# A change to a kernel

A Trainium2 kernel in raw Bass. Each change is traced through the code before it is run; then its result is given, and at the end why.

## The inputs

From the reference program:

~~~python
kernel_name = 'mk_cond_seq_d1_seqx_r2_fb3a59'
~~~

The reference program's inputs, by name, type and shape:

~~~text
x: float32 [4, 1024, 512]
cond_1024: float32 [4, 512]
mask_BxS_bk1: bool [4, 1024]
L0_cond_qkv_w: float32 [1536, 512]
L0_cond_qkv_b: float32 [1536]
L0_cond_proj_w: float32 [512, 512]
L0_cond_proj_b: float32 [512]
L0_cond_fc1_w: float32 [2048, 512]
L0_cond_fc1_b: float32 [2048]
L0_cond_fc2_w: float32 [512, 2048]
L0_cond_fc2_b: float32 [512]
L0_cond_ada_w: float32 [3072, 512]
L0_cond_ada_b: float32 [3072]
~~~

## The kernel

This version passes the check below. Parts that the changes do not touch are left out, as marked.

~~~python
from contextlib import ExitStack
import concourse.bass as bass
from concourse import mybir
F32 = mybir.dt.float32
F32R = mybir.dt.float32r
U8 = mybir.dt.uint8
ALU = mybir.AluOpType
ACT = mybir.ActivationFunctionType
AX_X = mybir.AxisListType.X
B, S, C = 4, 1024, 512
HEADS, HD, HIDDEN = 16, 32, 2048
EPS = 1e-6
P = 128
KT = C // P
TT = S // P
G = C // P
HG = HEADS // G
JT = HIDDEN // G // P
N = 512
HALVES = S // N
TILES = HG * TT
STACK = 3 * HD
MASK_ROW = STACK
# ... lines 24 to 37 left out
EARLY = HG - 1
# ... lines 39 to 43 left out
KEY_ORDER = [(0, 0), (0, 1), (0, 2), (1, 0), (1, 1), (0, 3), (1, 2), (1, 3)] + [(kt, h) for kt in range(2, TT) for h in range(HG)]
LAST_STORES = ((0, 4), (4, 6), (6, 7), (7, 8))
def known(index, value):
    return isinstance(index, int) and index == value
def fillers(n, with_mlp):
    if with_mlp:
        values = [("v", half, k) for half in range(HALVES) for k in range(KT)]
        paired = [("fc2", tt, term) for terms in ((0, 1), (2,)) for tt in range(2) for term in terms]
        slots = list(enumerate(values + paired + [("fc2", tt, term) for tt in range(2, TT - 2) for term in range(3)]))
        slots += [(27, ("fc2", TT - 2, 0)), (29, ("fc2", TT - 1, 0))]
        slots += [(TILES + 2 * i + term - 1, ("fc2", TT - 2 + i, term)) for i in range(2) for term in (1, 2)]
    elif n == G - 1:
        slots = [(4 * (c * KT + f), ("ada", 3 + c, f)) for c in range(2) for f in range(KT)]
        slots += [(t, ("v", half, k)) for half in range(HALVES) for k, t in enumerate(((5, 6, 7, 9), (17, 18, 19, 21))[half])]
        slots += [(t, ("proj", tt, 0)) for tt, t in enumerate((1, 3, 11, 13, 15, 23, 25, 27))]
    else:
        groups = [(what, half) for what in ("q", "k", "v") for half in range(HALVES)]
        pieces = []
        for index, (what, half) in enumerate(groups):
            pieces += [(what, half, k) for k in range(KT)]
# ... lines 64 to 70 stand in the diff
        at.setdefault(t, []).append((what, i, part))
        due[(what, i)] = t + 1
    return at, {t: [u for u in due if due[u] == t] for t in due.values()}
def tail_half(n, what, i):
    if n is None:
        return i % 2
    if n == G - 1:
        return 0 if what == "ada" else 1
    return (i + 1) % 2 if what == "proj" and i < 6 else i % 2
def held_earlier(n, what, i):
    order = []
    for units in (fillers(n, False)[0][t] for t in sorted(fillers(n, False)[0])):
        order += [(w, j) for w, j, part in units if part == 0]
    same = [u for u in order[:order.index((what, i))] if tail_half(n, *u) == tail_half(n, what, i)]
# ... lines 85 to 103 left out
def weighed_after(j):
# ... lines 105 to 107 left out
    return (0, 0) if j == HG * 2 - 1 else None
def keys_through(kt):
    return 1 + max(j for j, (k, h) in enumerate(KEY_ORDER) if k == kt)
def block_kernel(nc, x, cond_t, mask, wqkv, wproj, wfc1, wfc2, proj_b, fc2_b, ada_wt, ada_bt, ada_bg, out):
    x1_dram = nc.dram_tensor("x1_dram", (B, S, C), F32, kind="Internal").ap()
    gate_dram = nc.dram_tensor("gate_dram", (B, 2 * C), F32, kind="Internal").ap()
    bias_dram = nc.dram_tensor("bias_dram", (B, C), F32, kind="Internal").ap()
    with ExitStack() as ctx:
        def sb(name, shape, dt=F32):
            return ctx.enter_context(nc.sbuf_tensor(name, shape, dt))
        def sem(name):
            return ctx.enter_context(nc.semaphore(name))
# ... lines 120 to 122 left out
        x_next = sb("x_next", [P, TT, C])
        mlp_acc = sb("mlp_acc", [P, TT, C])
        h1_hi = sb("h1_hi", [P, KT, S], F32R)
        h1_lo = sb("h1_lo", [P, KT, S], F32R)
        k_st = sb("k_st", [P, HG, S], F32R)
        v_tok = sb("v_tok", [P, TT, P])
        mask_u8 = sb("mask_u8", [P, S], U8)
        ident = sb("ident", [P, P])
        head_sel = sb("head_sel", [2 * HG, P], F32R)
# ... lines 132 to 136 left out
        head_ones = max_rows[0:2 * HG, :]
        mod_all = sb("mod_all", [P, B, NMOD])
        mod = sb("mod", [P, NMOD])
        eps_col = sb("eps_col", [P, 1])
        table_warm = sb("table_warm", [P, 1])
# ... lines 142 to 155 left out
        (h2_hi, h2_lo), (ada_w,), (alt_q, alt_k) = in_turn(
            [("h2_hi", [P, KT, S], F32R), ("h2_lo", [P, KT, S], F32R)],
            [("ada_w", [P, 4, KT, C], F32)],
            [("alt_q", [P, HG, S], F32R), ("alt_k", [P, HG, S], F32R)],
        )
        ctx.enter_context(nc.sbuf_tensor("h2_region", [P, 2 * KT * S], F32))
        big = in_turn(
            [(f"u_{part}{j}", [P, S], F32R)
             for part, j in (("lo", 1), ("lo", 2), ("lo", 3), ("hi", 1), ("lo", 0), ("hi", 2), ("hi", 3), ("hi", 0))],
            [("probs", [P, 2 * HG, S], F32)],
            [("qf", [P, S], F32), ("q_lo", [P, S], F32R), ("k_hi", [P, S], F32R), ("q_hi", [P, S], F32R),
             ("u_lo0_room", [P, S], F32), ("kf", [P, S], F32), ("k_lo", [P, S], F32R)],
        )
        (u_lo1, u_lo2, u_lo3, u_hi1, u_lo0, u_hi2, u_hi3, u_hi0), (probs,), (qf, q_lo, k_hi, q_hi, _, kf, k_lo) = big
        u_hi, u_lo = (u_hi0, u_hi1, u_hi2, u_hi3), (u_lo0, u_lo1, u_lo2, u_lo3)
        ctx.enter_context(nc.sbuf_tensor("big_region", [P, 2 * HG * S], F32))
        (w_hi,), (den_bc, den_row) = in_turn(
            [("w_hi", [P, FC1_W], F32R)],
            [("den_bc", [P, S], F32), ("den_row", [2 * HG, S], F32R)],
# ... lines 175 to 184 left out
        (q_st,), (w2_hi, w2_lo), (_, w2_in) = in_turn(
            [("q_st", [P, HG, S], F32R)],
# ... lines 187 to 189 left out
        ctx.enter_context(nc.sbuf_tensor("q_region", [P, HG * S], F32))
        v_ch = sb("v_ch", [P, S])
        (attn_ch,), (gate1, row2) = in_turn(
            [("attn_ch", [P, S], F32)],
            [("gate1", [P, C], F32), ("row2", [P, C], F32)],
        )
        ctx.enter_context(nc.sbuf_tensor("attn_region", [P, S], F32))
        pair = [ctx.enter_context(nc.psum_tensor(f"pair{i}", [P, S], F32)) for i in range(3)]
        tail = ctx.enter_context(nc.psum_tensor("tail", [P, S], F32))
        consts_ready = sem("consts_ready")
        ident_zero = sem("ident_zero")
        stacks_primed = sem("stacks_primed")
        alt_primed = sem("alt_primed")
        small_loaded = sem("small_loaded")
        ada_loaded = [sem(f"ada_loaded{i}") for i in range(6)]
        silu_step = sem("silu_step")
        silu_exp = sem("silu_exp")
        silu_ready = sem("silu_ready")
        ada_done = sem("ada_done")
# ... lines 209 to 214 stand in the diff
        mask_spread = sem("mask_spread")
        mod_ready = [sem("mod1_ready"), sem("mod2_ready")]
        acc_loaded = sem("acc_loaded")
        var_ready = [sem("var1_ready"), sem("var2_ready")]
        std_ready = [sem("std1_ready"), sem("std2_ready")]
        norm_ready = [sem("norm1_ready"), sem("norm2_ready")]
        norm_t = [sem("norm1_t"), sem("norm2_t")]
        even_out = [sem("even1_out"), sem("even2_out")]
        odd_out = [sem("odd1_out"), sem("odd2_out")]
        norm_step = sem("norm1_step")
# ... lines 225 to 245 left out
        qk_w_ready = sem("qk_w_ready")
# ... lines 247 to 250 left out
        k_full_ready = sem("k_full_ready")
        q_hi_ready = sem("q_hi_ready")
        k_hi_ready = sem("k_hi_ready")
# ... lines 254 to 256 left out
        v_ch_ready = sem("v_ch_ready")
        v_t = sem("v_t")
        v_ready = sem("v_ready")
        q_loaded = [sem(f"q_stack_loaded{h}") for h in range(HG)]
        k_loaded = [sem(f"k_stack_loaded{h}") for h in range(HG)]
# ... lines 262 to 266 left out
        stat_ready = sem("stat_ready")
# ... lines 268 to 292 left out
        def row_block(dram, b):
            return dram[bass.ds(b, 1)].rearrange("o (t p) c -> p (o t) c", p=P)
        ada_late = mlp_acc[:, :, :].rearrange("p (i k) c -> p i k c", i=2)
        def ada(i):
            return ada_late[:, i - 3] if i in (3, 4) else ada_w[:, {0: 0, 1: 1, 2: 2, 5: 3}[i]]
# ... lines 298 to 316 left out
        def place(units, what, i):
            return pair[units.index((what, i)) % 3]
# ... lines 319 to 328 left out
                step(b * G, 0, b * G - G, b, ln2=b - 1)
                with eng.Fori(1, G - 1) as g:
                    step(b * G + g, g, b * G + g - G, b)
                step(b * G + G - 1, G - 1, b * G - 1, b, ln1=ln1, fin=b - 1)
            for b in range(1, B - 1):
                batch(b, b + 1)
            batch(B - 1, None)
        @block.sync
        def _(sp):
            sp.dma_start(cond[:, :], cond_t).then_inc(small_loaded, 16)
# ... lines 339 to 349 stand in the diff
                sp.dma_start(st[part * HD:(part + 1) * HD, h, :].bitcast(F32),
                             src[h * HD:(h + 1) * HD, :].bitcast(F32)).then_inc(loaded[h], 16)
            def stack_q(n):
                sp.wait_ge(q_hi_ready, n + 1)
                for part in (0, 1):
                    for h in range(HG):
                        stack_rows(q_hi, stacks(n)[0], part, h, q_loaded)
# ... lines 357 to 365 stand in the diff
                        sp.wait_ge(k_lo_ready, n + 1)
                    stack_rows(k_lo, stacks(n)[1], 1, h, k_loaded)
            def load_fc2(m, g):
                for c in range(JT):
                    sp.wait_ge(fc1_full, JT * HALVES * m + JT + c + 1)
                    sp.dma_start(w_in[:, c * C:(c + 1) * C], at(wfc2, g)[:, c * C:(c + 1) * C]).then_inc(chunk_loaded[c], 16)
            def load_fc1(m, g):
                sp.wait_ge(fc2_full, TT * m)
                sp.dma_start(w_in[:, :], at(wfc1, g)).then_inc(raw_loaded, 16)
            def load_gate(b):
                sp.dma_start(gate1[:, :], gate_dram[bass.ds(b, 1), 0:C].broadcast_to((P, C))).then_inc(gate1_loaded, 16)
            def load_bias(b):
                sp.dma_start(row2[:, :], bias_dram[bass.ds(b, 1), :].broadcast_to((P, C))).then_inc(bias_loaded, 16)
# ... lines 379 to 381 left out
            def load_wqkv(n):
                sp.wait_ge(v_ch_ready, HALVES * n)
                sp.dma_start(qkv_in[:, :], at(wqkv, n % G)).then_inc(wqkv_loaded, 16)
            def late_rows_and_denominators(n):
                for late, heads in ((0, slice(0, EARLY)), (1, slice(EARLY, HG))):
                    sp.wait_ge(stat_t_ready, 3 * n + late + 1)
                    sp.dma_start(stacks(n)[0][MAX_ROW:MAX_ROW + 2, heads, :].bitcast(F32).rearrange("r h (t j) -> r (h t) j", j=P),
                                 max_rows[turns[late][2], :]).then_inc(rows_loaded[late], 16)
                sp.wait_ge(stat_t_ready, 3 * n + 3)
                sp.dma_start(den_row[:, :].bitcast(F32).rearrange("h (t j) -> h t j", j=P),
                             den_rows[0:2 * TILES, :]).then_inc(den_loaded, 16)
# ... lines 393 to 400 stand in the diff
                    sp.dma_start(x_next[:, :, :], row_block(x, 1)).then_inc(x_loaded, 16)
                    for i in (3, 4):
                        sp.dma_start(ada(i), ada_wt[i]).then_inc(ada_loaded[i], 16)
                    sp.dma_start(w_proj[:, :], at(wproj, 0)).then_inc(wproj_loaded, 16)
                    sp.wait_ge(ada_done, 4)
                    sp.wait_ge(mask_rows, 2)
                    sp.dma_start(alt_k[STACK:STACK + 3, :, :].bitcast(F32), k_st[STACK:STACK + 3, :, :].bitcast(F32)).then_inc(alt_primed, 16)
                    sp.dma_start(alt_q[MASK_ROW:MASK_ROW + 1, :, :].bitcast(F32), q_st[MASK_ROW:MASK_ROW + 1, :, :].bitcast(F32)).then_inc(alt_primed, 16)
                    sp.wait_ge(gates_ready, 3)
                    sp.dma_start(gate_dram, gate_rows[:, :]).then_inc(gates_stored, 16)
# ... lines 411 to 414 left out
                if n < G - 1:
                    stack_q(n + 1)
                    stack_k(n + 1)
                else:
                    sp.wait_ge(k_full_ready, HALVES * (n + 1))
                    sp.dma_start(mask_u8[:, :], mask[ln1:ln1 + 1].broadcast_to((P, S))).then_inc(mask_loaded, 16)
                late_rows_and_denominators(n)
                if n < G - 1:
                    load_wqkv(n + 2)
# ... lines 424 to 426 left out
                if n == G - 1:
                    load_fc1(0, 0)
                    sp.wait_ge(ada_done, 6)
                    sp.dma_start(mlp_acc[:, :, :], fc2_b.broadcast_to((P, TT, C))).then_inc(mlp_acc_loaded, 16)
            def step(n, g, m, b, ln1=None, ln2=None, fin=None):
# ... lines 432 to 434 left out
                last_batch = known(b, B - 1)
                stack_q(n)
                if ln2 is not None:
                    sp.wait_ge(proj_added, TT * G * b)
                    sp.dma_start(row_block(x1_dram, ln2), attn_acc[:, :, :]).then_inc(x1_stored, 16)
                stack_k(n)
                if ln1 is not None:
                    sp.dma_start(mask_u8[:, :], mask[bass.ds(ln1, 1)].broadcast_to((P, S))).then_inc(mask_loaded, 16)
                if not (last_batch and known(g, G - 1)):
                    sp.wait_ge(v_ch_ready, HALVES * (n + 1))
# ... lines 445 to 447 left out
                if ln2 is not None:
                    load_bias(b)
                    sp.wait_ge(mask_rows, 2 * (b + 1))
                    for st in (k_st, q_st):
                        sp.dma_start(st[MASK_ROW:MASK_ROW + 1, 1:HG, :].bitcast(F32),
                                     st[MASK_ROW:MASK_ROW + 1, 0:1, :].broadcast_to((1, HG - 1, S)).bitcast(F32)).then_inc(mask_spread, 16)
                load_fc2(m, g)
                if ln2 is not None:
                    sp.wait_ge(x1_stored, 16 * b)
                    sp.dma_start(attn_acc[:, :, :], row_block(x, b)).then_inc(acc_loaded, 16)
# ... lines 458 to 460 left out
                if fin is not None:
                    sp.dma_start(x_next[:, :, :], row_block(x1_dram, fin)).then_inc(x1_again, 16)
                    sp.dma_start(row2[:, :], gate_dram[bass.ds(fin, 1), C:2 * C].broadcast_to((P, C))).then_inc(x1_again, 16)
                late_rows_and_denominators(n)
                load_fc1(m + 1, g + 1 if not known(g, G - 1) else 0)
                if ln2 is not None and not last_batch:
                    sp.wait_ge(even_low[1], TT // 2 * b)
                    sp.wait_ge(odd_low[1], TT // 2 * b)
                    sp.dma_start(x_next[:, :, :], row_block(x, b + 1)).then_inc(x_loaded, 16)
                if fin is not None:
                    sp.wait_ge(final_ready, b)
                    sp.dma_start(row_block(out, fin), mlp_acc[:, :, :]).then_inc(out_stored, 16)
                    sp.wait_ge(out_stored, 16 * b)
                    sp.dma_start(mlp_acc[:, :, :], fc2_b.broadcast_to((P, TT, C))).then_inc(mlp_acc_loaded, 16)
# ... lines 475 to 480 left out
            sp.dma_start(spare_row, gate_dram[B - 1:B, C:2 * C].broadcast_to((P, C))).then_inc(x1_again, 16)
# ... lines 482 to 487 left out
            for first, end in LAST_STORES:
                sp.wait_ge(final_ready, B - 1 + end)
                sp.dma_start(row_block(out, B - 1)[:, first:end, :], mlp_acc[:, first:end, :]).then_inc(out_stored, 16)
# ... lines 491 to 502 left out
        def _(pool):
            nc.gpsimd.memset(ident[:, :], 0.0).then_inc(ident_zero, 1)
            nc.gpsimd.memset(head_ones[:, :], 0.0).then_inc(ident_zero, 1)
            nc.gpsimd.memset(eps_col[:, :], EPS).then_inc(ident_zero, 1)
# ... lines 507 to 510 left out
            nc.gpsimd.affine_select(out=sel, in_=sel, compare_op=ALU.not_equal, fill=1.0,
                                    base=0, pattern=[[-1, HG], [0, HD]], channel_multiplier=1).then_inc(ident_zero, 1)
            pool.wait_ge(ident_zero, 4)
            nc.gpsimd.affine_select(out=sel, in_=sel, compare_op=ALU.not_equal, fill=1.0,
                                    base=-HG, pattern=[[-1, HG], [0, HD]], channel_multiplier=1).then_inc(ident_zero, 1)
# ... lines 516 to 529 left out
            def norm_low(which, b, tiles):
                for t in tiles:
                    pool.wait_ge(even_split[which], TT // 2 * b + t // 2 + 1)
                    cols = slice(t * P, (t + 1) * P)
                    nc.gpsimd.tensor_tensor(lows[which][:, :, cols], x_next[:, t, :].rearrange("p (k c) -> p k c", c=P),
# ... lines 535 to 538 left out
            def qk_weights_low(n):
                pool.wait_ge(qk_w_hi_ready, n + 1)
                qkv_low(0)
                qkv_low(1).then_inc(qk_w_ready, 1)
            def v_weights_low(n):
                pool.wait_ge(v_w_hi_ready, n + 1)
                qkv_low(2).then_inc(v_w_ready, 1)
            def q_low(n):
                pool.wait_ge(q_hi_ready, n + 1)
                nc.gpsimd.tensor_tensor(q_lo[:, :], qf[:, :], q_hi[:, :].bitcast(F32), ALU.subtract).then_inc(q_lo_ready, 1)
            def k_low(n):
# ... lines 550 to 555 stand in the diff
                    done = nc.gpsimd.tensor_tensor(attn_acc[:, t, :], attn_acc[:, t, :], row2[:, :], ALU.add)
                done.then_inc(acc_ready, 1)
            def gate_projection(n, b):
                pool.wait_ge(wproj_loaded, 16 * (n + 1))
                pool.wait_ge(gate1_loaded, 16 * (n + 1))
                nc.gpsimd.tensor_tensor(w_proj[:, :], w_proj[:, :], gate1[:, :], ALU.mult).then_inc(wproj_gated, 1)
            def finish(b):
                pool.wait_ge(x1_again, 32 * b)
                pool.wait_ge(fc2_added, TT * G * b)
                for t in range(TT):
                    done = nc.gpsimd.tensor_tensor(mlp_acc[:, t, :], mlp_acc[:, t, :], row2[:, :], ALU.mult)
                done.then_inc(mlp_gated, 1)
                pool.wait_ge(mlp_gated, b)
                for t in range(TT):
                    done = nc.gpsimd.tensor_tensor(mlp_acc[:, t, :], mlp_acc[:, t, :], x_next[:, t, :], ALU.add)
                done.then_inc(final_ready, 1)
            def step(n, g, m, b, ln1=None, ln2=None, fin=None):
                more = not (known(b, B - 1) and known(g, G - 1))
                if m is not None or known(n, 0):
                    q_low(n)
                    if ln2 is not None:
                        norm_low(1, ln2, range(0, TT // 2, 2))
                    k_low(n)
                if known(n, 0):
# ... lines 580 to 585 stand in the diff
                    pool.wait_ge(k_full_ready, HALVES * (n + 2))
                    nc.gpsimd.tensor_copy(k_hi[:, :], kf[:, :]).then_inc(k_hi_ready, 1)
                    k_low(n + 1)
                if ln2 is not None:
                    norm_low(1, ln2, range(TT // 2, TT, 2))
                if ln1 is not None:
                    norm_low(0, ln1, range(0, TT // 2, 2))
                if m is not None and more:
                    v_weights_low(n + 1)
                if ln1 is not None:
# ... lines 596 to 598 left out
                if known(g, 0):
# ... lines 600 to 610 left out
                elif known(g, G - 1):
# ... lines 612 to 624 left out
        def norm_evacuate(eng_is_act, which, b, t):
            for k in range(KT):
                src, o = norm_place(which, t)
                src = src[:, o + k * P:o + (k + 1) * P]
                dst = x_next[:, t, k * P:(k + 1) * P] if eng_is_act else src
# ... lines 630 to 637 left out
        def _(act):
            act.wait_ge(small_loaded, 64)
            nc.scalar.activation(silu[:, :], cond[:, :], ACT.Exp, scale=-1.0).then_inc(silu_exp, 1)
            def standard_deviation(which, b, part=None):
                ts = token_tiles(part)
                act.wait_ge(var_ready[which], b + 1 if part is None else 2 * b + part + 1)
                nc.scalar.activation(std[:, ts], mean_var[:, ts, 1], ACT.Sqrt, bias=eps_col[:, 0:1]).then_inc(std_ready[which], 1)
            def v_out(n, half, place):
                act.wait_ge(v_full, HALVES * n + half + 1)
                nc.scalar.activation(v_ch[:, half * N:(half + 1) * N], tail_place(place), ACT.Identity,
                                     bias=qkv_in[:, QKV_W + 2:QKV_W + 3]).then_inc(v_ch_ready, 1)
            def normalize2(b, m):
                act.wait_ge(w_ready, 2 * JT * m + JT)
                nc.scalar.activation(table_warm[:, :], eps_col[:, 0:1], ACT.Sqrt)
                for part in range(2):
                    standard_deviation(1, b, part)
                    act.wait_ge(norm2_shift, 2 * b + part + 1)
                    for t in range(TT)[token_tiles(part)]:
                        nc.scalar.activation(x_next[:, t, :], attn_acc[:, t, :], ACT.Identity, bias=shift[:, t:t + 1],
# ... lines 657 to 659 left out
            def even_high(which, b, tiles):
                for t in tiles:
                    evacuate(which, b, t)
                    act.wait_ge(even_out[which], TT // 2 * b + t // 2 + 1)
                    nc.scalar.activation(highs[which][:, :, t * P:(t + 1) * P],
                                         x_next[:, t, :].rearrange("p (k c) -> p k c", c=P), ACT.Copy).then_inc(even_split[which], 1)
            def gelus(m, alone=False, more=False, n=None, ln1=None, mask_b=None):
                for i in range(JT * HALVES):
                    j, half = i % JT, i // JT
                    act.wait_ge(fc1_full, JT * HALVES * m + i + 1)
                    if i == 1 and not alone:
                        for h in range(HG):
                            act.wait_ge(q_loaded[h], 16 * 3 * (n + 1))
                    if i == 2 and not alone:
                        act.wait_ge(k_lo_ready, n + 1)
                    if i == 3 and not alone:
                        for h in range(HG):
                            act.wait_ge(k_loaded[h], 16 * 3 * (n + 1))
# ... lines 678 to 684 left out
                    if more and i == V_SPLIT_AFTER:
                        v_weights_high(n + 1)
# ... lines 687 to 691 left out
            def v_weights_high(n):
                act.wait_ge(wqkv_loaded, 16 * (n + 1))
                nc.scalar.activation(qkv_hi[:, 2 * N:3 * N], qkv_in[:, 2 * N:3 * N], ACT.Copy).then_inc(v_w_hi_ready, 1)
# ... lines 695 to 699 left out
            def mask_rows_of_head(b, h):
                act.wait_ge(mask_loaded, 16 * (b + 1))
                row = mask_u8[MASK_ROW:MASK_ROW + 1, :]
                nc.scalar.activation(k_st[MASK_ROW:MASK_ROW + 1, h, :], row, ACT.Copy, scale=NEG, bias=-NEG)
                nc.scalar.activation(q_st[MASK_ROW:MASK_ROW + 1, h, :], row, ACT.Copy).then_inc(mask_rows, 2)
# ... lines 705 to 707 left out
                act.wait_ge(chunk_loaded[c], 16 * (m + 1))
                nc.scalar.activation(hi[:, cols], raw[:, cols], ACT.Copy).then_inc(w_hi_ready, 1)
            def evacuate(which, b, t):
                if t == 0:
                    act.wait_ge(mod_ready[which], 2 * b + 2 if which else b + 1)
                act.wait_ge(norm_t[which], TT * b + t + 1)
                norm_evacuate(True, which, b, t)
            def set_mask_rows(b):
                act.wait_ge(mask_loaded, 16 * (b + 1))
                act.wait_ge(stacks_primed, 1)
# ... lines 718 to 726 stand in the diff
                    q_high(0)
                    k_high(0)
                    for half in range(HALVES):
                        v_out(0, half, half)
                    return
                if n == 1:
                    standard_deviation(0, 1)
                act.wait_ge(v_t, n + 1)
                nc.scalar.activation(v_tok[:, :, :].rearrange("p t c -> p (t c)"), pair[V_PAIR][:, :], ACT.Copy).then_inc(v_ready, 1)
                if ln1 is not None:
# ... lines 737 to 743 left out
            def step(n, g, m, b, ln1=None, ln2=None, fin=None):
                if m is None:
                    lone_start(n, ln1)
                else:
# ... lines 748 to 757 left out
                    gelus(m, False, not (known(b, B - 1) and known(g, G - 1)), n, ln1, b if ln2 is not None else None)
                more = not (known(b, B - 1) and known(g, G - 1))
                due = fillers(n, m is not None)[1]
                units = query_units() + key_units()
                def moved_out(t):
                    for what, half in due.get(t, ()):
                        if what == "v" and more:
                            if known(n, 0) and half == 0:
                                act.wait_ge(gates_stored, 32)
                            v_out(n + 1, half, tail_half(None if m is not None else n, what, half))
# ... lines 768 to 778 left out
                if m is None and n < G - 1:
                    for h in range(HG):
                        act.wait_ge(q_loaded[h], 16 * 3 * (n + 2))
                        act.wait_ge(k_loaded[h], 16 * 3 * (n + 2))
                for j, (kt, h) in enumerate(KEY_ORDER):
# ... lines 784 to 788 left out
                    nc.scalar.activation(probs[:, (kt % 2) * HG + h, :], place(units, "key", j)[:, :], ACT.Exp).then_inc(exp_done, 1)
# ... lines 790 to 801 left out
        def _(dve):
# ... lines 803 to 822 left out
            def gate_row(row):
                nc.vector.tensor_tensor(gate_rows[:, row * C:(row + 1) * C], tail_place(row)[0:B, :],
                                        gate_bias[:, row * C:(row + 1) * C], ALU.add).then_inc(gates_ready, 1)
            def gated_bias_row():
                dve.wait_ge(gates_ready, 1)
                nc.vector.tensor_tensor(gate_bias[:, 0:C], gate_rows[:, 0:C], row2[0:B, :], ALU.mult).then_inc(gates_ready, 1)
            def pick_mod(which, b, part=None):
                if not known(b, 0):
                    dve.wait_ge(even_out[which], TT // 2 * b)
                vecs = slice(2 * KT * which, 2 * KT * (which + 1))
                if part is not None:
# ... lines 834 to 841 stand in the diff
                for t in range(TT):
                    last = nc.vector.bn_aggr(mean_var[:, t, :], bn6[:, t, :])
                last.then_inc(var_ready[0], 1)
            def normalize1(b):
                dve.wait_ge(std_ready[0], b + 1)
                nc.vector.reciprocal(rstd[:, :], std[:, :]).then_inc(norm_step, 1)
                dve.wait_ge(norm_step, 3 * b + 2)
                nc.vector.scalar_tensor_tensor(out=shift[:, :], in0=mean_var[:, :, 0], scalar=-1.0, in1=rstd[:, :],
                                               op0=ALU.mult, op1=ALU.mult).then_inc(norm_step, 1)
                dve.wait_ge(norm_step, 3 * b + 3)
                for t in range(TT):
                    nc.vector.tensor_scalar(x_next[:, t, :], x_next[:, t, :], rstd[:, t:t + 1], shift[:, t:t + 1],
                                            ALU.mult, ALU.add).then_inc(norm_ready[0], 1)
            def add_and_variance2(n, b, part):
# ... lines 856 to 858 left out
                for i, t in enumerate(ts):
# ... lines 860 to 899 left out
            def qk_weights_high(n):
                dve.wait_ge(wqkv_loaded, 16 * n + 16)
                nc.vector.tensor_scalar(qkv_in[:, 0:N], qkv_in[:, 0:N], SCALE, None, ALU.mult)
                nc.vector.tensor_scalar(qkv_in[:, QKV_W:QKV_W + 1], qkv_in[:, QKV_W:QKV_W + 1], SCALE, None, ALU.mult).then_inc(wq_scaled, 1)
                nc.vector.tensor_copy(qkv_hi[:, N:2 * N], qkv_in[:, N:2 * N])
                dve.wait_ge(wq_scaled, n + 1)
                nc.vector.tensor_copy(qkv_hi[:, 0:N], qkv_in[:, 0:N]).then_inc(qk_w_hi_ready, 1)
            def v_weights_high(n):
                nc.vector.tensor_copy(qkv_hi[:, 2 * N:3 * N], qkv_in[:, 2 * N:3 * N]).then_inc(v_w_hi_ready, 1)
            variance1(0)
            normalize1(0)
            qk_weights_high(0)
            v_weights_high(0)
            dve.wait_ge(ada_done, 2)
# ... lines 914 to 947 left out
            def mask_half(n, i, half, src):
                dst, ready = ((qf, q_full_ready), (kf, k_full_ready))[i]
                cols = slice(half * N, (half + 1) * N)
                dve.wait_ge(qkv_full, 2 * HALVES * n + HALVES * i + half + 1)
                nc.vector.scalar_tensor_tensor(out=dst[:, cols], in0=src,
                                               scalar=qkv_in[:, QKV_W + i:QKV_W + i + 1], in1=mask_u8[:, cols],
                                               op0=ALU.add, op1=ALU.mult).then_inc(ready, 1)
            def mask_q_or_k(n, i):
                for half in range(HALVES):
                    mask_half(n, i, half, pair[(Q_PAIR, K_PAIR)[i]][:, half * N:(half + 1) * N])
            def step(n, g, m, b, ln1=None, ln2=None, fin=None):
                if known(n, 0):
                    mask_q_or_k(n, 0)
# ... lines 961 to 973 stand in the diff
                    odd_high(0, ln1, (1, 3))
                    odd_high(0, ln1, (5, 7))
                if m is not None:
                    if ln2 is not None:
                        dve.wait_ge(mask_loaded, 16 * (b + 1))
                    mask_q_or_k(n, 0)
                    if ln2 is not None:
                        last_projection_and_norm2(n - 1, ln2)
                    if ln1 is not None:
                        pick_mod(0, ln1)
# ... lines 984 to 991 left out
                    if not known(g, 0):
# ... lines 993 to 1003 left out
                more = not (known(b, B - 1) and known(g, G - 1))
                due = fillers(n, m is not None)[1]
                units = query_units() + key_units()
                def max_split(i, first, end):
# ... lines 1008 to 1012 left out
                    nc.vector.tensor_tensor(max_cols[:, low], neg_max[:, first:end], max_cols[:, high], ALU.subtract).then_inc(stat_ready, 1)
                def turned_out(i):
                    _, rows, which = turns[i]
                    if i == 0:
                        dve.wait_ge(consts_ready, 2)
                        if not known(n, 0):
                            dve.wait_ge(den_loaded, 16 * n)
                    if i == 2:
                        dve.wait_ge(rows_loaded[0], 16 * (n + 1))
                        dve.wait_ge(rows_loaded[1], 16 * (n + 1))
                    dve.wait_ge(stat_turned, 3 * n + i + 1)
                    nc.vector.tensor_copy(rows[which, :], place(units, "turn", i)[which, 0:P]).then_inc(stat_t_ready, 1)
                def filled(t):
                    for what, i in due.get(t, ()):
                        if what == "fc2":
# ... lines 1028 to 1039 stand in the diff
                        u_last_low(m)
                    filled(t)
                    dve.wait_ge(score_full, TILES * n + t + 1)
                    nc.vector.tensor_reduce(neg_max[:, t:t + 1], place(units, "score", t)[:, :], AX_X, ALU.max,
                                            negate=True).then_inc(neg_max_ready, 1)
                    if t == EARLY_TILES - 1:
                        max_split(0, 0, EARLY_TILES)
                    if t == TURN0_AFTER + 1:
                        turned_out(0)
                max_split(1, EARLY_TILES, TILES)
                turned_out(1)
# ... lines 1051 to 1057 left out
                nc.vector.tensor_tensor(den_cols[:, TILES:2 * TILES], inv_den[:, :], den_cols[:, 0:TILES],
                                        ALU.subtract).then_inc(stat_ready, 1)
# ... lines 1060 to 1064 left out
                if m is None and n < G - 1:
                    qk_weights_high(n + 2)
                    v_weights_high(n + 2)
                elif m is not None and more:
                    qk_weights_high(n + 1)
                if known(n, 0) or ln2 is not None and not known(b, B - 1):
                    variance1(b + 1)
                if known(n, 1):
# ... lines 1073 to 1075 left out
                if known(g, 0):
# ... lines 1077 to 1102 left out
        def _(pe):
            pe.wait_ge(silu_ready, 1)
            sl = silu[:, :].rearrange("p (k b) -> p k b", b=B)
            def modulate_column(i, f):
                if f == 0:
                    pe.wait_ge(ada_loaded[i], 16)
                col = ((i if i < 2 else i - 1) * KT + f) * B
                for k in range(KT):
                    last = nc.tensor.matmul(tail[:, col:col + B], ada(i)[:, k, f * P:(f + 1) * P], sl[:, k, :],
                                            start=k == 0, stop=k == KT - 1)
                if f == KT - 1:
                    last.then_inc(ada_done, 1)
            def modulate_row(i, k, half):
                if k == 0:
                    pe.wait_ge(ada_loaded[i], 16)
                last = nc.tensor.matmul(tail_place(half)[0:B, :], sl[:, k, :], ada(i)[:, k, :], start=k == 0, stop=k == KT - 1)
                if k == KT - 1:
                    last.then_inc(ada_done, 1)
            def transpose_tile(which, b, t):
                src = x_next
# ... lines 1123 to 1130 left out
            def fc1(m, i, h2_lo_at=None):
# ... lines 1132 to 1137 left out
                for a, (w, h) in enumerate(((w_lo, h2_hi), (w_hi, h2_hi), (w_hi, h2_lo))):
# ... lines 1139 to 1157 left out
            def three_terms(dst, i, half, k):
                cols = slice((i * KT + k) * P, (i * KT + k + 1) * P)
                w_low = qkv_lo[:, cols]
                for a, (w, h) in enumerate(((w_low, h1_hi), (qkv_hi[:, cols], h1_hi), (qkv_hi[:, cols], h1_lo))):
# ... lines 1162 to 1174 left out
            def fc2_term(tt, term, u, w, half, alone=False):
# ... lines 1176 to 1180 left out
                elif term == 0 and tt == TT - 1 and not alone:
# ... lines 1182 to 1215 left out
            pe.wait_ge(qk_w_ready, 1)
            pe.wait_ge(even_low[0], TT // 4)
            pe.wait_ge(odd_low[0], TT // 4)
            def step(n, g, m, b, ln1=None, ln2=None, fin=None):
                if known(n, 0):
# ... lines 1221 to 1223 left out
                if m is not None or known(n, 0):
# ... lines 1225 to 1228 left out
                if m is not None or known(n, 0):
                    query_or_key(K_PAIR, 0)
                    if ln2 is None:
                        query_or_key(K_PAIR, 1)
                if known(n, 0):
                    for half in range(HALVES):
                        for k in range(KT):
                            v_piece(0, half, k, half)
                pe.wait_ge(v_ch_ready, HALVES * (n + 1))
                if ln2 is not None:
                    pe.wait_ge(proj_added, TT * n)
# ... lines 1240 to 1249 stand in the diff
                    for tt in range(TT):
                        if tt == 2:
                            pe.wait_ge(v_ready, n + 1)
                        if tt >= 4:
                            pe.wait_ge(proj_added, TT * n - TT + tt - 3)
                        project(n - 1, (tt,))
                if ln2 is not None:
                    pe.wait_ge(q_full_ready, HALVES * (n + 1))
                    for t in range(TT // 2):
                        transpose_tile(1, ln2, t)
# ... lines 1260 to 1282 left out
                elif ln1 is not None:
# ... lines 1284 to 1289 left out
                pe.wait_ge(mask_rows, 2 * (b + 1))
                if ln2 is not None:
                    pe.wait_ge(mask_spread, 32 * b)
                pe.wait_ge(q_full_ready, HALVES * (n + 1))
                pe.wait_ge(k_full_ready, HALVES * (n + 1))
                if m is not None:
                    pe.wait_ge(v_ready, n + 1)
                more = not (known(b, B - 1) and known(g, G - 1))
                at = fillers(n, m is not None)[0]
                if m is not None and not known(g, 0):
                    pe.wait_ge(proj_added, TT * n)
# ... lines 1301 to 1308 stand in the diff
                        if kt == 0:
                            if m is not None:
                                pe.wait_ge(fc2_added, TT * (m + 1))
                            elif n > 0:
                                pe.wait_ge(proj_added, TT * n)
                            pe.wait_ge(v_ch_ready, HALVES * (n + 2) if more else HALVES * (n + 1))
                        pe.wait_ge(exp_done, 2 * TILES * n + TILES + keys_through(kt))
                    for h in range(HG):
                        last = nc.tensor.matmul(tail[h * HD:(h + 1) * HD, half * N:(half + 1) * N],
                                                v_tok[:, kt, h * HD:(h + 1) * HD],
                                                probs[:, (kt % 2) * HG + h, half * N:(half + 1) * N],
                                                start=kt == 0, stop=kt == TT - 1)
                    last.then_inc(probs_used, 1)
                def free_half(what, i):
                    earlier, j = held_earlier(n, what, i) or (None, None)
# ... lines 1324 to 1330 stand in the diff
                        pe.wait_ge((q_full_ready, k_full_ready)[earlier == "k"], HALVES * (n + 1) + j + 1)
                    elif earlier == "v":
                        pe.wait_ge(v_ch_ready, HALVES * (n + 1) + j + 1)
                def fill(t):
                    for what, i, part in at.get(t, ()):
                        half = tail_half(None if m is not None else n, what, i)
                        if m is None and part == 0:
                            free_half(what, i)
                        if what == "fc2":
                            if i < 2 and part == 0 and more:
                                pe.wait_ge(v_ch_ready, HALVES * (n + 1) + i + 1)
                            fc2_piece(m, i, part)
                        elif what == "proj":
# ... lines 1344 to 1350 stand in the diff
                        elif more:
                            if m is not None and part == 0:
                                pe.wait_ge(u_ready, JT * HALVES * (m + 1) - 1 + i)
                            if ln1 is not None and part == 0:
                                pe.wait_ge(even_low[0], TT // 2 * ln1 + TT // 4 * (i + 1))
                                pe.wait_ge(odd_low[0], TT // 2 * ln1 + TT // 4 * (i + 1))
                            v_piece(n + 1, i, part, half)
                for p, (what, i) in enumerate(units):
                    if p >= 3:
                        before, prev = units[p - 3]
                        if before == "score":
                            pe.wait_ge(exp_done, 2 * TILES * n + prev + 1)
                        elif before == "key":
                            pe.wait_ge(exp_done, 2 * TILES * n + TILES + prev + 1)
                        elif before == "turn":
# ... lines 1366 to 1377 left out
                    if what == "score":
                        h, qt = i // TT, i % TT
                        if qt == 0:
                            pe.wait_ge(q_loaded[h], 16 * 3 * (n + 1))
                            pe.wait_ge(k_loaded[h], 16 * 3 * (n + 1))
# ... lines 1383 to 1387 left out
                    elif what == "turn":
                        pe.wait_ge(stat_ready, 3 * n + i + 1)
                        nc.tensor.transpose(dst[:, 0:P], turns[i][0][:, :], ident[:, :]).then_inc(stat_turned, 1)
                    elif what == "key":
# ... lines 1392 to 1409 left out
                if more and (m is not None or n == G - 1):
                    pe.wait_ge(qk_w_ready, n + 2)
# ... lines 1412 to 1438 left out
def kernel(x, cond_1024, mask_BxS_bk1, L0_cond_qkv_w, L0_cond_qkv_b, L0_cond_proj_w, L0_cond_proj_b,
# ... lines 1440 to 1452 left out
    ada = np.asarray(L0_cond_ada_w).reshape(6, C, KT, P).transpose(0, 3, 2, 1)
    ada_b = np.asarray(L0_cond_ada_b).reshape(6, KT, P)
    arrays = {
        "x": rows(x),
        "cond_t": rows(np.asarray(cond_1024).reshape(B, KT, P).transpose(2, 1, 0).reshape(P, KT * B)),
        "mask": rows(mask_BxS_bk1),
# ... lines 1459 to 1464 left out
        "ada_wt": rows(ada),
# ... lines 1466 to 1470 left out
    out = nc.dram_tensor("out_x", (B, S, C), F32, kind="ExternalOutput").ap()
# ... lines 1472 to 1474 left out
~~~

## The check

Each version is built for the chip and then run in the instruction-level simulator with its race detector on. The run must end, and the outputs must be finite and agree with the reference within bounds. A version can fail by a data race, a semaphore race, a deadlock, NaN or inf, wrong values, a read of memory that it has not written, or a refusal by the build. The simulator fills memory that was never written with NaN and refuses most reads of bytes that still belong to an earlier tile.

## Change 1, to the kernel above

~~~diff
--- before.py
+++ after.py
@@ -64,7 +64,10 @@
             if n:
                 pieces.insert(len(pieces) - 2, ("proj", index, 0))
         slots = list(enumerate(pieces))
-        if n:
+        if n == 0:
+            slots = [(HALVES * KT - 2 + t, piece) for t, piece in slots]
+            slots += [(half * KT + k, ("row", half, k)) for half in range(HALVES) for k in range(KT)]
+        else:
             slots += [(TILES + 2 * (tt - len(groups)), ("proj", tt, 0)) for tt in range(len(groups), TT)]
     at, due = {}, {}
     for t, (what, i, part) in sorted(slots):
@@ -209,6 +212,7 @@
         gates_ready = sem("gates_ready")
         mod_step = sem("mod_step")
         gates_stored = sem("gates_stored")
+        x_first = sem("x_first")
         x_loaded = sem("x_loaded")
         mask_loaded = sem("mask_loaded")
         mask_rows = sem("mask_rows")
@@ -339,11 +343,12 @@
             sp.dma_start(ada_bias[:, :], ada_bt).then_inc(small_loaded, 16)
             sp.dma_start(gate_bias[:, :], ada_bg.broadcast_to((B, 2 * C))).then_inc(small_loaded, 16)
             sp.dma_start(row2[0:B, :], proj_b[0].broadcast_to((B, C))).then_inc(small_loaded, 16)
-            sp.dma_start(x_next[:, :, :], row_block(x, 0)).then_inc(x_loaded, 16)
             sp.dma_start(ada(0), ada_wt[0]).then_inc(ada_loaded[0], 16)
+            sp.dma_start(mask_u8[:, :], mask[0:1].broadcast_to((P, S))).then_inc(mask_loaded, 16)
+            sp.dma_start(x_next[:, 0:TT // 2, :], row_block(x, 0)[:, 0:TT // 2, :]).then_inc(x_first, 16)
+            sp.dma_start(x_next[:, TT // 2:TT, :], row_block(x, 0)[:, TT // 2:TT, :]).then_inc(x_loaded, 16)
+            sp.dma_start(ada(1), ada_wt[1]).then_inc(ada_loaded[1], 16)
             sp.dma_start(qkv_in[:, :], at(wqkv, 0)).then_inc(wqkv_loaded, 16)
-            sp.dma_start(ada(1), ada_wt[1]).then_inc(ada_loaded[1], 16)
-            sp.dma_start(mask_u8[:, :], mask[0:1].broadcast_to((P, S))).then_inc(mask_loaded, 16)
             for i in (2, 5):
                 sp.dma_start(ada(i), ada_wt[i]).then_inc(ada_loaded[i], 16)
             def stack_rows(src, st, part, h, loaded):
@@ -357,9 +362,11 @@
                 sp.wait_ge(q_lo_ready, n + 1)
                 for h in range(HG):
                     stack_rows(q_lo, stacks(n)[0], 2, h, q_loaded)
-            def stack_k(n):
+            def stack_k(n, weights=None):
                 sp.wait_ge(k_hi_ready, n + 1)
                 for h in range(HG):
+                    if weights is not None and h == 2:
+                        load_wqkv(weights)
                     stack_rows(k_hi, stacks(n)[1], 0, h, k_loaded)
                     stack_rows(k_hi, stacks(n)[1], 2, h, k_loaded)
                     if h == 0:
@@ -393,8 +400,7 @@
             def lone_step(n, ln1):
                 if n == 0:
                     stack_q(0)
-                    stack_k(0)
-                    load_wqkv(1)
+                    stack_k(0, 1)
                     sp.dma_start(attn_acc[:, :, :], row_block(x, 0)).then_inc(acc_loaded, 16)
                     sp.wait_ge(even_low[0], TT // 2)
                     sp.wait_ge(odd_low[0], TT // 2)
@@ -550,6 +556,8 @@
                 pool.wait_ge(k_hi_ready, n + 1)
                 nc.gpsimd.tensor_tensor(k_lo[:, :], kf[:, :], k_hi[:, :].bitcast(F32), ALU.subtract).then_inc(k_lo_ready, 1)
             def start_sums(b):
+                if known(b, 0):
+                    pool.wait_ge(stat_ready, 3)
                 pool.wait_ge(acc_loaded, 16 * (b + 1))
                 pool.wait_ge(bias_loaded, 16 * (b + 1))
                 for t in range(TT):
@@ -580,6 +588,10 @@
                     qk_weights_low(1)
                     v_weights_low(1)
                 if m is None and n < G - 1:
+                    if n == 0:
+                        for h in range(HG):
+                            pool.wait_ge(q_loaded[h], 16 * 3)
+                            pool.wait_ge(k_loaded[h], 16 * 3)
                     pool.wait_ge(q_full_ready, HALVES * (n + 2))
                     nc.gpsimd.tensor_copy(q_hi[:, :], qf[:, :]).then_inc(q_hi_ready, 1)
                     q_low(n + 1)
@@ -718,9 +730,10 @@
                 row = mask_u8[MASK_ROW:MASK_ROW + 1, :].unsqueeze(1).broadcast_to((1, HG, S))
                 nc.scalar.activation(k_st[MASK_ROW:MASK_ROW + 1, :, :], row, ACT.Copy, scale=NEG, bias=-NEG).then_inc(mask_rows, 1)
                 nc.scalar.activation(q_st[MASK_ROW:MASK_ROW + 1, :, :], row, ACT.Copy).then_inc(mask_rows, 1)
+            set_mask_rows(0)
             act.wait_ge(consts_ready, 2)
+            nc.scalar.activation(table_warm[:, :], eps_col[:, 0:1], ACT.Sqrt)
             standard_deviation(0, 0)
-            set_mask_rows(0)
             even_high(0, 0, range(0, TT, 2))
             def lone_start(n, ln1):
                 if n == 0:
@@ -834,8 +847,13 @@
                     vecs = slice((2 * which + part) * KT, (2 * which + part + 1) * KT)
                 nc.vector.tensor_copy(mod[:, vecs], mod_all[:, bass.ds(b, 1), vecs].rearrange("p o f -> p (o f)")).then_inc(mod_ready[which], 1)
             def variance1(b):
-                dve.wait_ge(x_loaded, 16 * b + 16)
+                if known(b, 0):
+                    dve.wait_ge(x_first, 16)
+                else:
+                    dve.wait_ge(x_loaded, 16 * b + 16)
                 for t in range(TT):
+                    if known(b, 0) and t == TT // 2:
+                        dve.wait_ge(x_loaded, 16)
                     last = nc.vector.bn_stats(bn6[:, t, :], x_next[:, t, :])
                 last.then_inc(norm_step, 1)
                 dve.wait_ge(norm_step, 3 * b + 1)
@@ -961,13 +979,6 @@
                     mask_q_or_k(n, 1)
                     dve.wait_ge(v_t, 1)
                     nc.vector.tensor_copy(v_tok[:, :, :].rearrange("p t c -> p (t c)"), pair[V_PAIR][:, :]).then_inc(v_ready, 1)
-                    dve.wait_ge(ada_done, 3)
-                    gate_row(0)
-                    gated_bias_row()
-                    dve.wait_ge(ada_done, 4)
-                    gate_row(1)
-                    qk_weights_high(1)
-                    v_weights_high(1)
                 elif m is None and ln1 is not None:
                     pick_mod(0, ln1)
                     dve.wait_ge(mod_ready[0], ln1 + 1)
@@ -1028,12 +1039,20 @@
                             fc2_add(m, i, i % 2)
                         elif what == "proj":
                             add_projection((i,), n - 1, b, beside_scores=True)
+                        elif what == "row":
+                            dve.wait_ge(ada_done, 3 + i)
+                            gate_row(i)
+                            if i == 1:
+                                gated_bias_row()
                         elif what in ("q", "k"):
                             mask_half(n + 1, 0 if what == "q" else 1, i, tail_place(tail_half(n, what, i)))
                         elif what == "ada" and i == 4:
                             dve.wait_ge(ada_done, 6)
                             modulation(1)
                 for t in range(TILES):
+                    if known(n, 0) and t == 2:
+                        qk_weights_high(1)
+                        v_weights_high(1)
                     if m is not None and t == 1:
                         u_last_high(m)
                     if m is not None and t == 2:
@@ -1240,10 +1259,6 @@
                 for t in range(TT):
                     last = nc.tensor.transpose(pair[V_PAIR][:, t * P:(t + 1) * P], v_ch[:, t * P:(t + 1) * P], ident[:, :])
                 last.then_inc(v_t, 1)
-                if known(n, 0):
-                    for half, i in enumerate((2, 5)):
-                        for k in range(KT):
-                            modulate_row(i, k, half)
                 if m is not None and not known(g, 0):
                     pe.wait_ge(q_full_ready, HALVES * (n + 1))
                     pe.wait_ge(wproj_gated, n)
@@ -1301,8 +1316,6 @@
                 if m is None:
                     if n % 2:
                         pe.wait_ge(alt_primed, 32)
-                    if n < G - 1:
-                        pe.wait_ge(qk_w_ready, n + 2)
                 units = query_units() + key_units()
                 def weigh(kt, half):
                     if half == 0:
@@ -1324,7 +1337,9 @@
                     if earlier is None and n > 0:
                         pe.wait_ge(attn_ready, HALVES * n)
                     elif earlier is None:
-                        pe.wait_ge(gates_ready, 3)
+                        pe.wait_ge(v_ch_ready, i + 1)
+                    if earlier == "row":
+                        pe.wait_ge(gates_ready, j + 1)
                     if earlier == "proj":
                         pe.wait_ge(proj_added, TT * (n - 1) + j + 1)
                     elif earlier in ("q", "k"):
@@ -1344,7 +1359,11 @@
                             if i == 0:
                                 pe.wait_ge(wproj_gated, n)
                             project(n - 1, (i,), beside_scores=True)
+                        elif what == "row":
+                            modulate_row((2, 5)[i], part, half)
                         elif what in ("q", "k"):
+                            if what == "q" and i == 0 and part == 0:
+                                pe.wait_ge(qk_w_ready, n + 2)
                             query_or_key_piece(0 if what == "q" else 1, i, part, tail_place(half))
                         elif what == "ada":
                             modulate_column(i, part)
~~~

### Trace

1. The diff, in order.
- `fillers`: for n == 0 the q/k/v pieces move to slots 6..29, and new "row" pieces take slots 0..7.
- New semaphore `x_first`.
- SP start: `x_next` is loaded in two halves. The mask comes earlier, and `ada(1)` comes before `qkv_in`.
- `stack_k(0, 1)` issues `load_wqkv(1)` at h == 2.
- Pool: `start_sums(0)` waits `stat_ready` 3. At n == 0 there are `q_loaded`/`k_loaded` 48 waits before `q_hi` is rewritten.
- ACT: `set_mask_rows(0)` runs earlier, and a `table_warm` Sqrt is added.
- DVE: `variance1(0)` takes two waits. Gate rows move into `filled`, and weight splits for n = 1 move to t == 2.
- PE: `modulate_row` becomes a filler, `qk_w_ready` is waited at the first q piece, and `free_half` learns "row".

2. Filler table for n = 0. TILES = 32, KT = 4, HALVES = 2. There are 24 pieces, shifted by 2*4-2 = 6. Row 0 holds slots 0..3 and is due at 4; row 1 holds 4..7 and is due at 8. q0 holds 6..9 and is due at 10; q1 holds 10..13 and is due at 14; v1 ends at 29 and is due at 30. Every due value is inside `range(TILES)`. Slots 6 and 7 hold two pieces each, q0 in half 0 and row 1 in half 1, because `tail_half` gives i % 2. A half of `tail` is 512 fp32, one bank, so interleaved groups do not clear each other's written bits.

3. Bank reuse in `tail`. Could a row matmul overwrite v before ACT has read it? Row 0 finds earlier None and waits `v_ch_ready` 1; row 1 waits 2. PE has already passed `v_ch_ready, HALVES*(n+1)` = 2. q0 then finds row 0 and waits `gates_ready` 1, which is the increment of `gate_row(0)`, the reader of bank 0. q1 finds row 1 and waits `gates_ready` 2, the increment of `gate_row(1)`. At DVE t = 4 the read is of half 0 while PE writes half 1. At t = 8 the read is of half 1, and PE may only write half 0 until `gates_ready` is 2. No bank conflict arises there.

4. Counting `gates_ready`. `gate_row(0)` makes 1, `gate_row(1)` 2, `gated_bias_row` 3. The last waits 1 and rereads `gate_rows[:, 0:C]`, written by the operation that made 1. All three increments come from the one in-order DVE queue. The Trainium skill's VectorE page says the DRAIN does not make a same-engine read-after-write safe and names a semaphore as one cure, and this one is present. SP still waits 3 before the gate store.

5. `ada_done`. Columns 0 and 1 make 2; row 2 makes 3 and row 5 makes 4. DVE waits `3 + i`, so 3 at t = 4 and 4 at t = 8. The later columns make 5 and 6 in step G-1, as SP and DVE expect. SP's `ada_done` 4 still guards the `alt_k`/`alt_q` priming over `ada_w`.

6. Cycle test around the scores.
- PE score 0 needs `q_loaded[0]` and `k_loaded[0]` at 48. SP issues both sets before its `ada_done` 4 wait.
- `load_wqkv(1)` in the middle of `stack_k` waits `v_ch_ready` 2. That comes from `v_out(0, ...)`, after `k_high(0)` and the PE v pieces, none of which needs a stacked head.
- DVE t = 2 needs `wqkv_loaded` 32, already issued, and then releases Pool's `qk_weights_low(1)`. PE waits `qk_w_ready` 2 only at slot 6.
- PE at slot 6 waits `gates_ready` 1, made at DVE t = 4, needing scores 0..3 only. Slot 10 waits `gates_ready` 2, made at t = 8, needing scores 0..7.
- ACT's `gates_stored` 32 wait sits before v half 0 of n + 1, due at 26, long after t = 8.

No cycle shows.

7. Does the early `load_wqkv(1)` overwrite live bytes? The q and k biases are read in `mask_q_or_k(0, ...)`, before `q_hi_ready` and `k_hi_ready`. The v bias is read by `v_out`, which gives `v_ch_ready` 2. The low splits preceded the projections that led there. That closes it.

8. Removed DVE waits. `qk_weights_high(1)` and `v_weights_high(1)` overwrite `qkv_hi`, which PE read in the q, k and v pieces for n = 0. The former `ada_done` 3 wait covered that. The line `dve.wait_ge(v_t, 1)` remains ahead of the loop, and PE makes `v_t` after those pieces, with matmuls completing in program order. Pool's rewrite of `qkv_lo` waits `qk_w_hi_ready` 2 and inherits this order.

9. `qf` and `kf` rewrites. DVE writes `qf` for n = 1 at t = 10. PE has passed `q_loaded[0]` at 48, whose third part was issued after `q_lo_ready` 1, so `q_low(0)` has read `qf`. `k_loaded[0]` covers `kf` likewise through `k_lo_ready`. The DMA reads of `q_hi`, `q_lo`, `k_hi`, `k_lo` for all four heads are covered by the new Pool waits at 16*3. No n = 1 increment can help meet them, since `stack_q(1)` needs the `q_hi_ready` 2 that Pool makes afterwards.

10. `start_sums(0)` and `stat_ready` 3. `row2` shares `attn_ch`'s region. Could DVE need `acc_ready` before making `stat_ready` 3? The third increment is the `den_cols` subtraction, directly after the score loop, and `attn_ch` is a result of the later weighing. Pool's call lies in the left-out `known(g, 0)` block, after the printed `k_low(1)`, so ACT's `q_loaded` 96 wait before the keys is not behind it. On the printed lines there is no cycle; the exact call is not printed.

11. Start of the program. `x_first` 16 covers tiles 0..3 and `x_loaded` 16 covers 4..7, waited at t == 4 before `bn_stats`. The batch 1 load brings `x_loaded` to 32, matching 16*b + 16. `set_mask_rows(0)` keeps its own `mask_loaded` and `stacks_primed` waits. The priming lines are left out, but nothing printed makes them wait on ACT's deviation. `table_warm` reads `eps_col` behind `consts_ready` 2, the same guard the deviation has. Both operands are SBUF and legal for ScalarE.

12. n = 1 and 2. PE's wait `qk_w_ready, n + 2` moves to q half 0 part 0, the first user of the new q/k weights. v pieces come last in the list; their own weight wait would be in left-out lines. For n = 0, `gate_rows` appears to share a buffer that `gates_stored` protects. The n = 0 contents of `v_ch` were read before `v_t` 1, which DVE has awaited.

13. Weighing. Every moved access has a printed ordering. The riskiest is q0's write into `tail` half 0 beside the gate-row reads, closed by `pe.wait_ge(gates_ready, j + 1)`. The remaining doubt lies in hidden aliases of `gate_bias` and the placement of `start_sums`. The forecast is a pass.

Verdict before the run: it passes the check (chance of passing: 77 in 100).

### Result

The version passed the check.

## Why change 1 passed

A near version failed with a data race:

~~~text
RaceCondition: Single-core race (core 0)
WRITE(k_hi) without proper synchronization with prior op READ(k_hi) that updates k_stack_loaded3 to 32, but this WRITE only waited on k_stack_loaded3 >= 0. The prior op is SDMA packets on HWDGE queue of SP (qSPDynamicHW) engines 0,1,2,3,4,5,6,7,8,9,10,11,12,13,14,15 (#35 on engine 0).
Prior Instruction I-92 :  SP DMACopy out=[dt.float32@k_st_set+265216:[[4096, 32], [1, 1024]]] in=[dt.float32@k_hi_set+98304:[[1024, 32], [1, 1024]]] queue=qSPDynamicHW mode=Copy oob_is_err=True cce_op=AluOpType.bypass single_packet=False ant_dge_precooked=False  update:S[k_stack_loaded3]+=16
[cut]
~~~

From that version to this one:

~~~diff
--- before.py
+++ after.py
@@ -589,4 +589,8 @@
                     v_weights_low(1)
                 if m is None and n < G - 1:
+                    if n == 0:
+                        for h in range(HG):
+                            pool.wait_ge(q_loaded[h], 16 * 3)
+                            pool.wait_ge(k_loaded[h], 16 * 3)
                     pool.wait_ge(q_full_ready, HALVES * (n + 2))
                     nc.gpsimd.tensor_copy(q_hi[:, :], qf[:, :]).then_inc(q_hi_ready, 1)
~~~

The easiest place to break was Pool's n = 0 rewrite of `k_hi`. The change puts `load_wqkv(weights)` ahead of the stack copies of heads 2 and 3. DVE waits `wqkv_loaded` 32 in `qk_weights_high(1)`, which leads through `q_full_ready` and `k_full_ready` to Pool's copies. The `wqkv_loaded` count no longer says anything about the later-issued head 2 and 3 copies. Head 2 is still covered on this chain, because PE waits `k_loaded[2]` at t = 16, ahead of the pieces of k half 1 in slots 18..21. Head 3 is not: PE waits `k_loaded[3]` only at t = 24, while k half 1 is due at slot 22.

The added loops make Pool wait 48, three copies of 16, on every `q_loaded[h]` and `k_loaded[h]`. Without them, the near version's Pool write of `k_hi` is reported against I-92: head 3's copy (offset 98304 = 96 × 1024), which raises `k_stack_loaded3` to 32.

In the kernel before the change, `load_wqkv(1)` followed all of `stack_k(0)`. Likely that protected `k_hi`: the Trainium skill's DMA page says the semaphore increment is strongly ordered after every earlier write of that SDMA engine, so the full `wqkv_loaded` count implied the earlier stack copies. The detector's use of this is inferred. The deciding rule, from the message and that page: the source of an SP DMA may be overwritten by another engine's compute only after a wait that implies the DMA reading it has completed.

The trace in hindsight. The forecast was right. Step 9 decided it: the Pool waits at `16*3` close the `q_hi` and `k_hi` rewrites. It did not see why they became necessary; step 7 checked `load_wqkv(1)` only for overwritten bytes, not for the order its completion had carried.

Step 10, "directly after the score loop": false. `max_split(1, EARLY_TILES, TILES)`, `turned_out(1)` and left-out lines stand between. Step 13, "Every moved access has a printed ordering": false, since step 10 itself found the `start_sums` call unprinted.

Step 10 (that call), step 11 (priming) and step 12 (later v wait, `gate_rows` alias) rested on left-out lines or guesses; step 3 used the partly printed `held_earlier`. The pass settles these doubts for the simulator only; a chip is not run.

To carry over. When a DMA is moved ahead of others on its queue, check whether a wait on its completion also vouched for those others, and whether each of their source buffers still has its own wait before being rewritten.
